# Edge-masked graph attention layer with a quantised gated feed-forward block

A Trainium2 kernel in raw Bass, and a series of changes to it. Each change is traced through the code, then its result is given.

The kernel normalises 384 rows of 1024 channels, runs attention over eight pairs of heads under an edge mask, applies an output projection and ends in a quantised gated feed-forward block. SP streams 56 weight chunks through a two-slot `stage`; ACT copies each of the first 52 into the high half of a four-slot `ring`, and the last four into `QT` and `AT`, and Pool subtracts to get the low half, so that fp32r matmuls can run as three passes. PE interleaves the projections, scores, transposed probabilities and weighted sums of neighbouring pairs in a function `pair`, in fixed PSUM banks. ACT and DVE evacuate those banks, ACT taking the high part and the exponentials, DVE the low part and the normalisation. All order between engines comes from counting semaphores such as `w_high`, `w_low`, `w_used`, `proj_high`, `proj_low`, `t_low` and `o_full`, several of which start above zero.

## The inputs

The reference program's inputs, by name, type and shape:

~~~text
x: float32 [384, 1024]
src: int32 [6528]
dst: int32 [6528]
edge_type_5: int32 [6528]
L0_gnn_edge_type_weights: float32 [4]
L0_gnn_wq: float32 [1024, 1024]
L0_gnn_bq: float32 [1024]
L0_gnn_wk: float32 [1024, 1024]
L0_gnn_bk: float32 [1024]
L0_gnn_wv: float32 [1024, 1024]
L0_gnn_bv: float32 [1024]
L0_gnn_wiq: float32 [1024, 1024]
L0_gnn_biq: float32 [1024]
L0_gnn_wik: float32 [1024, 1024]
L0_gnn_bik: float32 [1024]
L0_gnn_wiv: float32 [1024, 1024]
L0_gnn_biv: float32 [1024]
L0_gnn_wo: float32 [1024, 1024]
L0_gnn_bo: float32 [1024]
L0_ffn_clip_x: float32 [1]
L0_ffn_clip_down: float32 [1]
L0_ffn_w_gate: float32 [352, 1024]
L0_ffn_w_up: float32 [352, 1024]
L0_ffn_w_down: float32 [1024, 352]
~~~

## The kernel

This version passes the check below. Parts that the changes do not touch are left out, as marked.

~~~python
from contextlib import ExitStack
import concourse.bass as bass
from concourse import mybir
F32 = mybir.dt.float32
F32R = mybir.dt.float32r
BF16 = mybir.dt.bfloat16
F16 = mybir.dt.float16
I32 = mybir.dt.int32
ALU = mybir.AluOpType
ACT = mybir.ActivationFunctionType
X_AXIS = mybir.AxisListType.X
AXES = (X_AXIS, mybir.AxisListType.XY)
P = 128
N = 384
NT = N // P
C = 1024
KT = C // P
PAIRS = 8
D = 64
HC = C // 2
E = 6528
EPS = 7
EC = 8 * EPS
ONE_HOT = (7, 6)
I_F = 352
I_TILES = [(0, P), (P, P), (2 * P, I_F - 2 * P)]
IT = len(I_TILES)
RING = 4
STAGE = 2
CV, CIV, CQ, CK, CPAIR, CO = 0, 8, 16, 24, 32, 48
CHUNKS = 56
AHEAD = 2
MAGIC = 1.5 * 2.0 ** 23
NO_EDGE = -1e30
QMAX = 127.0
LN_EPS = 1e-5
SCALE = 1.0 / D ** 0.5
BIAS_V, BIAS_Q, BIAS_K, BIAS_IQ, BIAS_IK, BIAS_IV = (KT * i for i in range(6))
CODE_LOW = -108
def gnn_ffn(nc, x, weights, biases, bias_o, edge_cols, edge_rows, edge_w, clips,
            w_gate_up, w_down, key_rows, down_scale_row, out):
    with ExitStack() as ctx:
        def sb(name, shape, dt):
            return ctx.enter_context(nc.sbuf_tensor(name, shape, dt))
        def sem(name):
            return ctx.enter_context(nc.semaphore(name))
        X = sb("X", [P, NT, C], F32)
        XT = [sb(f"XT{i}", [P, KT, N], F32R) for i in range(2)]
        AT = [sb(f"AT{i}", [P, KT, N], F32R) for i in range(2)]
        QT = [sb(f"QT{i}", [P, KT, N], F32R) for i in range(2)]
        V2 = sb("V2", [P, NT, C], F32)
        stage = sb("stage", [P, STAGE, C], F32)
        ring = [sb(f"ring{i}", [P, RING, C], F32R) for i in range(2)]
        scratch = sb("scratch", [P, 3 * NT * N], F32)
        PT = [[sb(f"PT{h}{i}", [P, NT, N], F32R) for i in range(2)] for h in range(2)]
        QP = [[sb(f"QP{h}{i}", [P, N], F32R) for i in range(2)] for h in range(2)]
        KP = [sb(f"KP{i}", [P, N], F32R) for i in range(2)]
        VP = [sb(f"VP{i}", [P, NT, P], F32R) for i in range(2)]
        guT = sb("guT", [P, KT, 2 * I_F], BF16)
        wdT = sb("wdT", [P, IT, C], BF16)
        ident = sb("ident", [P, P], F32)
        wide = sb("wide", [P, 5 * P], BF16)
        tri = sb("tri", [P, P], BF16)
# ... lines 64 to 73 left out
        ew = sb("ew", [P, 8, 4], F32)
        clip = sb("clip", [P, 4, 2], F32)
        stats = sb("stats", [P, NT, 2, 6], F32)
        mv = sb("mv", [P, NT, 2], F32)
        rs = sb("rs", [P, 6, NT], F32)
        smx = sb("smx", [P, 4, 2 * NT], F32)
        wsc = sb("wsc", [P, 3, 2 * IT], F32)
        kinds = sb("kinds", [P, 4], F32)
        dsc = sb("dsc", [P, 4, KT], F32)
        ds_row = key_row[0:KT, :]
        gmx = sb("gmx", [P, 13], F32)
        nmean = sb("nmean", [P, NT], F32)
        PS = ctx.enter_context(nc.psum_tensor("PS", [P, 8, HC], F32))
        PROJ, TPOSE, SCORE, OUT = 0, 2, 4, 6
        ACC = 4
# ... lines 89 to 96 left out
        SM = [scratch[:, h * NT * N:(h + 1) * NT * N].rearrange("p (t n) -> p t n", t=NT) for h in range(2)]
# ... lines 98 to 110 left out
        WO, GATE, UP, DOWN, RED = (0, 4, 6), (0, 1, 2), (3, 6, 7), (0, 1, 2, 3, 6, 7), ((2, 3), (4, 5))
        def wo_chunk(c):
            if c < RING:
                return [ring[i][:, c, :] for i in range(2)]
            area, at_c = (QT, (c - RING) * C) if c < 7 else (AT, 0)
            return [area[i][:, :, :].rearrange("p k n -> p (k n)")[:, at_c:at_c + C] for i in range(2)]
        def xq_ps(b):
            return PS[:, 4 + b, :].bitcast(BF16)[:, 0:2 * N].rearrange("p (k n) -> p k n", k=2)
# ... lines 119 to 189 left out
        class Chain:
            def __init__(self, eng, s):
                self.eng, self.sem, self.n = eng, s, 0
            def link(self, ins):
                ins.then_inc(self.sem, 1)
                self.n = self.n + 1
            def join(self):
                self.eng.wait_ge(self.sem, self.n)
            def step(self, ins):
                self.link(ins)
                self.join()
        block = ctx.enter_context(nc.Block())
        @block.sync
        def _(sp):
            def load(c, slot):
                sp.dma_start(stage[:, slot, :], weights[bass.ds(c, 1), :, :].rearrange("c p n -> p (c n)")
                             ).then_inc(stage_in[slot], 16)
            def load_ffn(i, j):
                slot = j % 2
                sp.wait_ge(ffn_q, 4 * i + (j + 1))
                buf = 2 if (i, j) == (0, 1) else slot
                if j < IT:
                    sp.dma_start(gu_in[buf], w_gate_up[bass.ds(IT * i + j, 1), :, :].rearrange(
                        "s p (b n) -> p (s b) n", b=2)
                                 ).then_inc(ffn_in[slot], 16)
                sp.dma_start(dn_in[buf], w_down[bass.ds(4 * i + j, 1), :, :].rearrange("s p n -> p (s n)")
                             ).then_inc(ffn_in[slot], 16)
            for t in (0, 2):
                sp.dma_start(X[:, t, :], x[t * P:(t + 1) * P, :]).then_inc(x_in[t], 16)
            for c in range(STAGE):
                load(c, c)
            def chunks(first, last):
                with sp.Fori(first // 2, last // 2) as i:
                    for j in range(2):
                        sp.wait_ge(w_low, 2 * i + (j - 1))
                        load(2 * i + j, j)
            chunks(2, 4)
            sp.wait_ge(keys_made, 1)
            sp.dma_start(key_rows, key_row[:, :]).then_inc(keys_out, 16)
            sp.wait_ge(keys_out, 16)
            def keys_and_chunks(first, last):
                with sp.Fori(first, last) as i:
                    for j in range(2):
                        sp.wait_ge(key_used, 2 * i + (j + 1))
                        sp.dma_start(key_bc[:, j, :, :], key_rows[bass.ds((2 * i + j) * EPS, EPS), :].unsqueeze(0)
                                     .to_broadcast([P, EPS, P])).then_inc(key_in[j], 16)
                        sp.wait_ge(w_low, 2 * i + (j + 3))
                        load(2 * i + (j + 4), j)
            keys_and_chunks(0, 2)
            sp.wait_ge(t_full, KT)
            load_ffn(0, 0)
            keys_and_chunks(2, 3)
            load_ffn(0, 1)
            keys_and_chunks(3, 4)
            for s in range(2, 8):
                sp.wait_ge(w_low, s + 9)
                load(s + 10, s % STAGE)
                if s == 3:
                    sp.wait_ge(key_used, 8 + 2)
                load_ffn(s // 4, s % 4)
            chunks(18, 20)
            chunks(20, 38)
            sp.wait_ge(ds_made, 1)
            sp.dma_start(down_scale_row.rearrange("(s p) -> s p", p=P), ds_row[:, :]).then_inc(dsc_out, 16)
            chunks(38, CHUNKS)
            sp.wait_ge(dsc_out, 16)
            sp.wait_ge(w_low, CHUNKS - 1)
            sp.dma_start(ds_bc, down_scale_row.rearrange("(a n) -> a n", a=1).to_broadcast([P, C])
                         ).then_inc(dsbc_in, 16)
            for m in range(NT):
                for hf in range(2):
                    cs = slice(hf * HC, (hf + 1) * HC)
                    sp.wait_ge(y_out[hf], m + 1)
                    sp.dma_start(out[m * P:(m + 1) * P, cs], X[:, m, cs]).then_inc(out_done, 16)
            sp.wait_ge(out_done, 16 * 2 * NT)
        @block.gpsimd
        def _(pool):
            pool.memset(ident[:, :], 0.0).then_inc(consts, 1)
            pool.memset(wide[:, :], 0.0).then_inc(consts, 1)
            pool.memset(tri[:, :], 1.0).then_inc(consts, 1)
            pool.memset(ones[:, :], 1.0).then_inc(consts, 1)
# ... lines 271 to 281 left out
            pool.iota(code_e[:, :], pattern=[[4, EC]], base=CODE_LOW + 127,
                      channel_multiplier=0).then_inc(consts, 1)
            def low(c, slot):
                pool.wait_ge(w_high, c + 1)
                pool.tensor_tensor(ring[1][:, slot, :], stage[:, slot % STAGE, :],
                                   ring[0][:, slot, :].bitcast(F32), ALU.subtract).then_inc(w_low, 1)
            for c in range(CIV):
                low(c, c % RING)
# ... lines 290 to 292 left out
                if c >= 2:
                    m, hf = (c - 2) // 2, c % 2
                    cs = slice(hf * HC, (hf + 1) * HC)
                    pool.tensor_tensor(X[:, m, cs], X[:, m, cs], bo_bc[:, cs], ALU.add).then_inc(bo_added, 1)
            with pool.Fori(0, 6) as i:
                for j in range(4):
# ... lines 299 to 301 left out
            def spare_low(c):
                pool.wait_ge(w_high, c + 1)
                high, low_part = wo_chunk(c - CO)
                pool.tensor_tensor(low_part, stage[:, c % STAGE, :], high.bitcast(F32), ALU.subtract).then_inc(w_low, 1)
            def pair_v(u):
                pool.wait_ge(o_full, 2 * u + 1)
                pool.tensor_copy(VP[0][:, :, :], V2[:, :, bass.ds(u * P, P)]).then_inc(vp_high, 1)
                pool.wait_ge(vp_high, u + 1)
                pool.sem_inc(vp_seen, 1)
                pool.tensor_tensor(VP[1][:, :, :], V2[:, :, bass.ds(u * P, P)],
                                   VP[0][:, :, :].bitcast(F32), ALU.subtract).then_inc(vp_low, 1)
            pair_v(0)
            with pool.Fori(0, 3) as i:
                for b in range(2):
                    low(4 * i + (38 + 2 * b), (2 + 2 * b) % RING)
                    pair_v(2 * i + (b + 1))
                    low(4 * i + (39 + 2 * b), (3 + 2 * b) % RING)
            low(50, 2)
            low(51, 3)
            spare_low(52)
            pair_v(7)
            for c in range(53, CHUNKS):
                spare_low(c)
# ... lines 325 to 329 left out
        def _(act):
# ... lines 331 to 333 left out
            act.dma_start(edges[:, :, :], edge_cols).then_inc(edges_in, 16)
            act.dma_start(bias[:, :], biases).then_inc(small_in, 16)
            act.dma_start(ew[:, 0, :], edge_w.rearrange("(a n) -> a n", a=1).to_broadcast([P, 4])
                          ).then_inc(small_in, 16)
# ... lines 338 to 341 left out
            chain.step(act.activation(rs[:, 4, :], kinds[:, 0:NT], ACT.Sqrt))
            def high(c2, c, slot):
                act.wait_ge(stage_in[slot % STAGE], 16 * (c2 + 1))
                act.wait_ge(w_used, c + 1)
                act.activation(ring[0][:, slot, :], stage[:, slot % STAGE, :], ACT.Copy).then_inc(w_high, 1)
            def spare_high(c):
                act.wait_ge(stage_in[c % STAGE], 16 * (c // 2 + 1))
                act.wait_ge(w_used, RING + (CO if c == CHUNKS - 1 else CO - 1))
                act.activation(wo_chunk(c - CO)[0], stage[:, c % STAGE, :], ACT.Copy).then_inc(w_high, 1)
            def t_take(tau, bank, dst):
                act.wait_ge(t_full, tau + 1)
                act.activation(dst, PS[:, bank, 0:N], ACT.Copy).then_inc(t_high, 1)
            for m in range(NT):
# ... lines 355 to 360 left out
            def early(dst, chunk0, bias0):
                with act.Fori(0, 2) as i:
                    for j in range(4):
                        high(2 * i + ((chunk0 + AHEAD + j) // 2), 4 * i + (chunk0 + AHEAD + j), (j + AHEAD) % RING)
                        act.wait_ge(w_used, 4 * i + (RING + chunk0 + j + 1))
                        act.activation(dst[0][:, bass.ds(4 * i + j, 1), :].rearrange("p k n -> p (k n)"),
                                       PS[:, PROJ + j % 2, 0:N], ACT.Identity,
                                       bias=bias[:, bass.ds(4 * i + (bias0 + j), 1)]).then_inc(proj_high, 1)
            act.wait_ge(small_in, 3 * 16)
            early(AT, CV, BIAS_V)
            act.wait_ge(bo_added, 2 * NT)
            with act.Fori(0, 2) as i:
                for j in range(4):
                    high(2 * i + ((CIV + AHEAD + j) // 2), 4 * i + (CIV + AHEAD + j), (j + AHEAD) % RING)
                    if j == 3:
                        act.wait_ge(w_used, 4 * i + (RING + CIV + 4))
                        for m in range(NT):
                            act.activation(V2[:, m, bass.ds(i * HC, HC)], PS[:, ACC + m, :], ACT.Copy
# ... lines 379 to 387 left out
            chain.step(act.activation(ew[:, 2, :], ew[:, 1, :], ACT.Exp, scale=-1.0))
            act.activation(ew[:, 3, :], ew[:, 2, :], ACT.Ln, bias=1.0).then_inc(soft_in, 1)
            act.activation(clip[:, 1, :], clip[:, 0, :], ACT.Exp, scale=-1.0).then_inc(soft_in, 1)
            early(QT, CQ, BIAS_Q)
            early(AT, CK, BIAS_K)
            def q_high(t):
                act.wait_ge(w_used, 2 * t + (RING + CPAIR + 1))
                for h in range(2):
                    r = slice(h * D, h * D + D)
                    ins = act.activation(QP[h][0][r, :], PS[r, PROJ, 0:N], ACT.Identity,
                                         bias=bias[r, bass.ds(t + BIAS_IQ, 1)])
                ins.then_inc(proj_high, 1)
            def k_high(t):
                act.wait_ge(w_used, 2 * t + (RING + CPAIR + 2))
                act.activation(KP[0][:, :], PS[:, PROJ + 1, 0:N], ACT.Identity,
                               bias=bias[:, bass.ds(t + BIAS_IK, 1)]).then_inc(proj_high, 1)
            def exps(p, h):
                act.wait_ge(nb_ready, 2 * p + (h + 1))
                for m in range(NT):
                    ins = act.activation(SM[h][:, m, :], SM[h][:, m, :], ACT.Exp, scale=SCALE,
                                         bias=smx[:, 1, h * NT + m:h * NT + m + 1],
                                         accum_out=smx[:, 2, h * NT + m:h * NT + m + 1])
                ins.then_inc(exp_done, 1)
            def o_take(u, h):
                r = slice(h * D, h * D + D)
                act.wait_ge(o_full, 2 * u + (h + 2))
                act.activation(XT[0][r, bass.ds(u, 1), :].rearrange("p k n -> p (k n)"), PS[r, OUT + h, 0:N],
                               ACT.Identity, bias=bias[r, bass.ds(u + BIAS_IV, 1)]).then_inc(o_high, 1)
            def probs_high(u, first, last):
                for n in range(first, last):
                    t_take(6 * u + (8 + n), TPOSE + n % 2, PT[n // NT][0][:, n % NT, :])
# ... lines 419 to 421 left out
            k_high(0)
            high(18, 36, 0)
            exps(0, 0)
            q_high(1)
            exps(0, 1)
            probs_high(0, 0, 2)
            k_high(1)
            high(18, 37, 1)
            def pair(u, half, c, slot):
                probs_high(u, 2, 6)
                high(half, c, slot)
                o_take(u, 0)
                exps(u + 1, 0)
                q_high(u + 2)
                exps(u + 1, 1)
                probs_high(u + 1, 0, 2)
                o_take(u, 1)
                k_high(u + 2)
                high(half, c + 1, slot + 1)
            with act.Fori(0, 3) as i:
                for b in range(2):
                    pair(2 * i + b, 2 * i + (19 + b), 4 * i + (38 + 2 * b), (2 + 2 * b) % RING)
            high(25, 50, 2)
            probs_high(6, 2, 6)
            high(25, 51, 3)
            o_take(6, 0)
            spare_high(52)
            exps(7, 0)
            spare_high(53)
            exps(7, 1)
# ... lines 452 to 459 left out
            for m in range(NT):
                act.wait_ge(var_ready, NT + m + 1)
                act.activation(rs[:, 1, m:m + 1], rs[:, 0, m:m + 1], ACT.Sqrt).then_inc(root_ready, 1)
                act.activation(V2[:, m, :], X[:, m, :], ACT.Identity, bias=nmean[:, m:m + 1]).then_inc(centred, 1)
            chain.step(act.activation(rs[:, 4, :], kinds[:, 0:NT], ACT.Sigmoid))
            act.wait_ge(centred, NT)
            act.wait_ge(x_scaled, 1)
            for hf in range(2):
                for m in range(NT):
                    half = V2[:, m, hf * HC:(hf + 1) * HC]
                    act.activation(half, half, ACT.Copy, scale=rs[:, 5, m:m + 1]).then_inc(t_ready, 1)
            for k in range(KT // 2):
                act.wait_ge(xqt_full, k + 1)
                act.activation(xqT[:, 2 * k:2 * k + 2, :], xq_ps(k % 2), ACT.Copy).then_inc(xqt_evac, 1)
            act.wait_ge(scales_ready, 1)
            for i, (_, iw) in enumerate(I_TILES):
                act.wait_ge(gu_full, i + 1)
                act.activation(sig[0:iw, i, :], PS[0:iw, GATE[i], 0:N], ACT.Sigmoid,
                               scale=wsc[0:iw, 2, i:i + 1]).then_inc(sig_ready, 1)
            act.wait_ge(h_scale, 1)
            for i, (_, iw) in enumerate(I_TILES):
# ... lines 481 to 485 left out
        def _(pe):
# ... lines 487 to 490 left out
            for m in range(NT):
                pe.wait_ge(y_ready, m + 1)
                for k in range(KT):
                    ins = pe.transpose(PS[:, k, m * P:(m + 1) * P], V2[:, m, k * P:(k + 1) * P], ident[:, :])
                    if m == NT - 1:
                        ins.then_inc(t_full, 1)
            def passes(outs, lhs, rhs, start, stop):
                for n, (a, b) in enumerate(((0, 0), (0, 1), (1, 0))):
                    ins = pe.matmul(outs, lhs[a], rhs[b], start=start and n == 0, stop=stop and n == 2,
                                    skip_group_check=True)
                return ins
            def begin(c, a):
                pe.wait_ge(w_low, c + 1)
                if a is not None:
                    pe.wait_ge(proj_low, a + 1)
            def part(slot, bank, src, ks, after=None, turned=False):
                w = [ring[i][:, slot, :].rearrange("p (k o) -> p k o", k=KT) for i in range(2)]
                for k in ks:
                    if turned:
                        pe.wait_ge(t_low, k + 3)
                    ins = passes(PS[:, PROJ + bank, 0:N], [w[i][:, k, :] for i in range(2)],
                                 [src[i][:, k, :] for i in range(2)], k == 0, k == KT - 1)
                    if after and k < KT - 1:
                        after(k)
                return ins
            def finish(ins):
                ins.then_inc(w_used, 1)
            def project(c, a, slot, src):
                begin(c, a)
                finish(part(slot, slot % 2, src, range(KT)))
# ... lines 521 to 525 left out
            def ffn_turn(i, j):
                pe.wait_ge(ffn_q, 4 * i + (j + 3))
                pe.wait_ge(ffn_evac, 4 * i + (j + 1))
                if j < IT:
                    iw = I_TILES[j][1]
                    for k in range(KT):
                        pe.transpose(gu_ps[:, k, 0:iw], gu_q[0:iw, k // 4, k % 4 * P:(k % 4 + 1) * P], wide[0:iw, 2 * P:2 * P + iw])
                for t, (i0, iw) in enumerate(I_TILES):
                    ins = pe.transpose(dn_ps[0:iw, t, :], dn_q[:, i0:i0 + iw], wide[:, 2 * P:3 * P])
                ins.then_inc(ffn_full, 1)
            with pe.Fori(0, 2) as i:
                for j in range(4):
                    pe.wait_ge(w_low, 4 * i + (CIV + j + 1))
                    pe.wait_ge(proj_low, 2 * j + 4)
                    w = [ring[s][:, j, :].rearrange("p (k o) -> p k o", k=2) for s in range(2)]
                    for k2 in range(2):
# ... lines 542 to 551 left out
            for s in range(NT):
                pe.matmul(PS[:, ACC + s, 0:N], diag[:, :], wide[:, (2 - s) * P:(5 - s) * P], start=True, stop=False,
                          skip_group_check=True)
            def edge(e, slot):
                pe.wait_ge(oh_ready, e + 1)
                for s in range(NT):
                    ins = pe.matmul(PS[:, ACC + s, 0:N], onehot[:, slot, 0, s * P:(s + 1) * P],
                                    onehot[:, slot, 1, :], start=False, stop=False, skip_group_check=True)
                ins.then_inc(oh_used, 1)
# ... lines 561 to 571 left out
                    project(4 * i + (CK + j), 4 * i + (16 + j), j, XT)
            pe.wait_ge(ffn_evac, 8 + 1)
            pe.transpose(PS[0:KT, TPOSE, 0:P], dsc[:, 1, :], ident[:, :]).then_inc(ds_turned, 1)
            def score(p, m):
                for h in range(2):
                    pe.wait_ge(s_free, 6 * p + (2 * m + h + 1))
                    passes(PS[:, SCORE + h, 0:N], [QP[h][s][:, m * P:(m + 1) * P] for s in range(2)],
                           [KP[s][:, :] for s in range(2)], True, True).then_inc(s_full, 1)
            def turn_probs(u, h, m):
                if m == 0:
                    pe.wait_ge(p_ready, 2 * u + (h + 1))
                pe.wait_ge(t_low, 6 * u + (8 + 3 * h + m + 1))
                for n in range(NT):
                    ins = pe.transpose(PS[:, TPOSE + (h * NT + m) % 2, n * P:(n + 1) * P],
                                       SM[h][:, n, m * P:(m + 1) * P], ident[:, :])
                ins.then_inc(t_full, 1)
            def weigh(u, h):
                pe.wait_ge(vp_low, u + 1)
                pe.wait_ge(t_low, 6 * u + (8 + 3 * h + 3 + 2))
                pe.wait_ge(o_low, 2 * u + (h + 1))
                for m in range(NT):
                    ins = passes(PS[:, OUT + h, 0:N], [VP[s][:, m, :] for s in range(2)],
                                 [PT[h][s][:, m, :] for s in range(2)], m == 0, m == NT - 1)
                ins.then_inc(o_full, 1)
# ... lines 596 to 598 left out
            part(2, 0, QT, range(0, 4))
            pe.wait_ge(proj_low, 26 + 2)
            score(0, 0)
            part(2, 0, QT, range(4, 6))
# ... lines 603 to 610 left out
            def pair(u, c0, slot0):
                a0 = 2 * u + 28
                begin(c0, a0)
                part(slot0, 0, QT, range(0, 4))
                turn_probs(u, 0, 2)
                turn_probs(u, 1, 0)
                part(slot0, 0, QT, range(4, 6))
                turn_probs(u, 1, 1)
                turn_probs(u, 1, 2)
                finish(part(slot0, 0, QT, range(6, 8)))
                pe.wait_ge(proj_low, a0 + 2)
                score(u + 1, 0)
                weigh(u, 0)
                score(u + 1, 1)
                begin(c0 + 1, a0 + 1)
                part(slot0 + 1, 1, AT, range(0, 2))
                score(u + 1, 2)
                part(slot0 + 1, 1, AT, range(2, 6))
                weigh(u, 1)
                finish(part(slot0 + 1, 1, AT, range(6, 8)))
                turn_probs(u + 1, 0, 0)
                turn_probs(u + 1, 0, 1)
            with pe.Fori(0, 3) as i:
                for b in range(2):
                    pair(2 * i + b, 4 * i + (36 + 2 * b), 2 * b)
            def output(m, hf, j):
                w = [chunk[:, :].rearrange("p (k o) -> p k o", k=2) for chunk in wo_chunk(4 * hf + j)]
                if m == 0:
                    pe.wait_ge(w_low, CO + 4 * hf + j + 1)
                    pe.wait_ge(o_low, 4 * (j + 1) + 2)
                for k2 in range(2):
                    k = 2 * j + k2
                    ins = passes(PS[:, WO[m] + hf, :], [XT[i][:, k, m * P:(m + 1) * P] for i in range(2)],
                                 [w[i][:, k2, :] for i in range(2)], k == 0, k == KT - 1)
                if j == 3:
                    ins.then_inc(wo_full, 1)
            pe.wait_ge(proj_low, 42)
            output(0, 0, 0)
            turn_probs(6, 0, 2)
            turn_probs(6, 1, 0)
            score(7, 0)
            turn_probs(6, 1, 1)
            turn_probs(6, 1, 2)
            score(7, 1)
            weigh(6, 0)
            score(7, 2)
            weigh(6, 1)
            output(0, 0, 1)
            output(0, 0, 2)
            turn_probs(7, 0, 0)
            turn_probs(7, 0, 1)
            output(0, 1, 0)
            turn_probs(7, 0, 2)
            turn_probs(7, 1, 0)
            output(0, 1, 1)
            turn_probs(7, 1, 1)
            turn_probs(7, 1, 2)
            weigh(7, 0)
            output(0, 1, 2)
            weigh(7, 1)
            for m in range(NT):
                for hf in range(2):
                    for j in range(3 if m == 0 else 0, 4):
                        output(m, hf, j)
            def reduce_max(n):
                row, all_rows = RED[n]
                for i in range(3):
                    pe.wait_ge(red_t, 3 * n + i + 1)
                    ins = pe.transpose(PS[0:1, row, i * P:(i + 1) * P], gmx[:, 4 * n + i:4 * n + i + 1], ident[:, :])
                ins.then_inc(red_b, 1)
                pe.wait_ge(red_m, n + 1)
                pe.matmul(PS[:, all_rows, 0:1], ones[:, :], gmx[0:1, 8:9], start=True, stop=True).then_inc(red_b, 1)
            reduce_max(0)
            def turn_ints(k):
                pe.wait_ge(xq_ready, k // 2 * NT + NT)
                if k >= 2:
                    pe.wait_ge(xqt_evac, k - 1)
                for k2 in range(2):
                    for m in range(NT):
                        cs = slice((k % 2 * 2 + k2) * P, (k % 2 * 2 + k2 + 1) * P)
                        ins = pe.transpose(xq_ps(k % 2)[:, k2, m * P:(m + 1) * P], xq[k // 2][:, m, cs],
                                           wide[:, 2 * P:3 * P])
                ins.then_inc(xqt_full, 1)
            for hf in range(2):
                turn_ints(2 * hf)
                turn_ints(2 * hf + 1)
                pe.wait_ge(xqt_evac, 2 * hf + 2)
                for g in range(2):
                    for i, (i0, iw) in enumerate(I_TILES):
                        for k in range(4 * hf, 4 * hf + 4):
                            ins = pe.matmul(PS[0:iw, (GATE, UP)[g][i], 0:N], guT[:, k, g * I_F + i0:g * I_F + i0 + iw],
                                            xqT[:, k, :], start=(k == 0), stop=(k == KT - 1), skip_group_check=True)
                        if hf == 1:
                            ins.then_inc(gu_full, 1)
            reduce_max(1)
            for t in range(2 * NT):
                m, hf = t // 2, t % 2
                for i, (_, iw) in enumerate(I_TILES):
                    if t == 0:
                        pe.wait_ge(hq_ready, i + 1)
                    ins = pe.matmul(PS[:, DOWN[t], :], hq[0:iw, i, m * P:(m + 1) * P],
                                    wdT[0:iw, i, hf * HC:(hf + 1) * HC], start=(i == 0), stop=(i == IT - 1))
                ins.then_inc(d_full, 1)
        @block.vector
        def _(dve):
# ... lines 716 to 724 left out
            def moments(m):
                for g in range(2):
                    chain.link(dve.bn_stats(stats[:, m, g, :], X[:, m, g * HC:(g + 1) * HC]))
                chain.join()
                chain.step(dve.bn_aggr(mv[:, m, :], stats[:, m, :, :].rearrange("p a b -> p (a b)")))
                dve.tensor_scalar(rs[:, 0, m:m + 1], mv[:, m, 1:2], LN_EPS, None, ALU.add).then_inc(var_ready, 1)
            def norm(n, m):
                v, root, inv, two = (rs[:, c, m:m + 1] for c in range(4))
                dve.wait_ge(root_ready, NT * n + m + 1)
                chain.step(dve.reciprocal(inv, root))
                chain.step(dve.scalar_tensor_tensor(two, inv, v, root, ALU.mult, ALU.add))
                chain.step(dve.tensor_scalar(two, two, 0.5, None, ALU.mult))
                chain.step(dve.reciprocal(inv, two))
                dve.tensor_scalar(V2[:, m, :], X[:, m, :], mv[:, m, 0:1], inv,
                                  ALU.subtract, ALU.mult).then_inc(y_ready, 1)
            for m in range(NT):
                dve.wait_ge(x_in[m], 16)
# ... lines 742 to 746 left out
            dve.scalar_tensor_tensor(key_row[:, :], edge_row[:, 0, :], float(N), edge_row[:, 1, :],
                                     ALU.mult, ALU.add).then_inc(keys_made, 1)
            def t_rest(tau, bank, high, low):
                dve.wait_ge(t_high, tau + 1)
                dve.tensor_tensor(low, PS[:, bank, 0:N], high.bitcast(F32), ALU.subtract).then_inc(t_low, 1)
            for k in range(KT):
                t_rest(k, k, XT[0][:, k, :], XT[1][:, k, :])
            SRC, DST, KEY, TYP, NEG, VAL = range(6)
# ... lines 755 to 764 left out
            chain.link(dve.tensor_tensor(ecol[:, VAL, :], ecol[:, TYP, :], code_e[:, :].bitcast(F32), ALU.mult))
            chain.link(dve.tensor_copy(iota[:, :], iota_i))
            chain.link(dve.memset(gmx[:, 4:4 + IT], 0.0))
            dve.tensor_scalar(diag[:, :], ident[:, :], 1.75 * 2.0 ** (CODE_LOW - 4), None,
                              ALU.mult).then_inc(diag_ready, 1)
            for h in range(2):
                r = slice((1 - h) * D, (1 - h) * D + D)
                for s in range(2):
                    chain.link(dve.memset(QP[h][s][r, :].bitcast(F32), 0.0))
            def tile_low(a, k, b, dst, col):
                dve.wait_ge(proj_high, a + 1)
                at_k = [dst[s][:, bass.ds(k, 1), :].rearrange("p k n -> p (k n)") for s in range(2)]
                dve.scalar_tensor_tensor(at_k[1], PS[:, PROJ + b, 0:N], bias[:, bass.ds(col, 1)],
                                         at_k[0].bitcast(F32), ALU.add, ALU.subtract).then_inc(proj_low, 1)
            dve.wait_ge(small_in, 3 * 16)
            def to_ints(both, turned):
# ... lines 781 to 796 left out
            def later_edge(s, b, n):
                dve.wait_ge(key_in[b], n)
                cols = bass.ds(s * EPS, EPS) if not isinstance(s, int) else slice(s * EPS, (s + 1) * EPS)
                dve.wait_ge(key_used, s + 2)
                chain.step(dve.tensor_tensor(same[:, :, :], key_bc[:, b, :, :],
                                             ecol[:, KEY, cols].unsqueeze(2).to_broadcast([P, EPS, P]),
                                             ALU.is_equal))
                chain.step(dve.tensor_tensor(same[:, :, :], same[:, :, :],
                                             tri[:, :].unsqueeze(1).to_broadcast([P, EPS, P]), ALU.mult))
                dve.tensor_reduce(dup[:, cols], same[:, :, :], X_AXIS, ALU.max).then_inc(key_used, 1)
            def ffn_step(i, j):
                dve.wait_ge(ffn_in[j % 2], [64 * i + 32, 48 * i + 32, 64 * i + 64, 48 * i + 48][j])
                buf = 2 if (i, j) == (0, 1) else j % 2
                gu = [(gu_in[buf], gu_q, wsc, bass.ds(IT * i + j, 1))] if j < IT else []
                to_ints(gu + [(dn_in[buf], dn_q, dsc, bass.ds(4 * i + j, 1))], 4 * i + (j + 1))
# ... lines 812 to 830 left out
            def one_hot(first, before, n):
                for s in range(n):
                    e = first + s
                    dve.wait_ge(oh_used, before + (min(s, ONE_HOT[1] - 1) + 1 + EPS))
                    dve.tensor_scalar(onehot[:, s, 0, :], iota[:, :], ecol[:, SRC, bass.ds(e, 1)],
                                      ecol[:, VAL, bass.ds(e, 1)], ALU.is_equal, ALU.mult)
                    dve.tensor_scalar(onehot[:, s, 1, :], iota[:, :], ecol[:, DST, bass.ds(e, 1)],
                                      None, ALU.is_equal).then_inc(oh_ready, 1)
            def q_tile(s, b):
                tile_low(s + 8, s, b, QT, s + BIAS_Q)
            ROUND = sum(ONE_HOT)
# ... lines 842 to 868 left out
                chain.step(dve.tensor_tensor(mask, mask, SM[1], ALU.add))
            chain.n = base + 8
            dve.wait_ge(ds_turned, 1)
            dve.tensor_copy(ds_row[:, :], PS[0:KT, TPOSE, 0:P]).then_inc(ds_made, 1)
            def q_low(t):
                dve.wait_ge(proj_high, 2 * t + 25)
                for h in range(2):
                    r = slice(h * D, h * D + D)
                    ins = dve.scalar_tensor_tensor(QP[h][1][r, :], PS[r, PROJ, 0:N], bias[r, bass.ds(t + BIAS_IQ, 1)],
                                                   QP[h][0][r, :].bitcast(F32), ALU.add, ALU.subtract)
                ins.then_inc(proj_low, 1)
            def k_low(t):
                dve.wait_ge(proj_high, 2 * t + 26)
                dve.scalar_tensor_tensor(KP[1][:, :], PS[:, PROJ + 1, 0:N], bias[:, bass.ds(t + BIAS_IK, 1)],
                                         KP[0][:, :].bitcast(F32), ALU.add, ALU.subtract).then_inc(proj_low, 1)
            def masked(p, m):
                for h in range(2):
                    dve.wait_ge(s_full, 6 * p + (2 * m + h + 1))
                    dve.sem_inc(s_seen, 1)
                    dve.tensor_tensor_reduce(SM[h][:, m, :], PS[:, SCORE + h, 0:N], mask[:, m, :], 1.0, -3e38,
                                             ALU.add, ALU.max, smx[:, 0, h * NT + m:h * NT + m + 1]
                                             ).then_inc(s_free, 1)
            def negate(p):
                dve.wait_ge(s_free, 6 * p + (6 + 2))
                for h in range(2):
                    hs = slice(h * NT, (h + 1) * NT)
                    dve.tensor_scalar(smx[:, 1, hs], smx[:, 0, hs], -SCALE, None, ALU.mult).then_inc(nb_ready, 1)
            def normalise(p, h):
                hs = slice(h * NT, (h + 1) * NT)
                dve.wait_ge(exp_done, 2 * p + (h + 1))
                chain.step(dve.reciprocal(smx[:, 3, hs], smx[:, 2, hs]))
                for m in range(NT):
                    ins = dve.tensor_scalar(SM[h][:, m, :], SM[h][:, m, :], smx[:, 3, h * NT + m:h * NT + m + 1],
                                            None, ALU.mult)
                ins.then_inc(p_ready, 1)
            def o_rest(u, h):
                r = slice(h * D, h * D + D)
                at_u = [XT[s][r, bass.ds(u, 1), :].rearrange("p k n -> p (k n)") for s in range(2)]
                dve.wait_ge(o_high, 2 * u + (h + 1))
                dve.scalar_tensor_tensor(at_u[1], PS[r, OUT + h, 0:N], bias[r, bass.ds(u + BIAS_IV, 1)],
                                         at_u[0].bitcast(F32), ALU.add, ALU.subtract).then_inc(o_low, 1)
            q_low(0)
            k_low(0)
# ... lines 912 to 916 left out
            q_low(1)
            normalise(0, 1)
            def probs_low(u, first, last):
                for n in range(first, last):
                    t_rest(6 * u + (8 + n), TPOSE + n % 2, PT[n // NT][0][:, n % NT, :], PT[n // NT][1][:, n % NT, :])
            probs_low(0, 0, 2)
            k_low(1)
            def pair(u, proj=True):
                probs_low(u, 2, 6)
                masked(u + 1, 0)
                masked(u + 1, 1)
                masked(u + 1, 2)
                negate(u + 1)
                o_rest(u, 0)
                normalise(u + 1, 0)
                if proj:
                    q_low(u + 2)
                normalise(u + 1, 1)
                probs_low(u + 1, 0, 2)
                o_rest(u, 1)
                if proj:
                    k_low(u + 2)
            base = chain.n
            with dve.Fori(0, 3) as i:
                for b in range(2):
                    chain.n = 4 * i + (base + 2 * b)
                    pair(2 * i + b)
            chain.n = base + 12
# ... lines 945 to 948 left out
            def greatest(n):
                row, all_rows = RED[n]
                dve.wait_ge(red_b, 2 * n + 1)
                dve.tensor_reduce(gmx[0:1, 8:9], PS[0:1, row, 0:3 * P], X_AXIS, ALU.max).then_inc(red_m, 1)
                dve.wait_ge(red_b, 2 * n + 2)
                chain.step(dve.tensor_tensor(gmx[:, 9 + n:10 + n], PS[:, all_rows, 0:1], clip[:, 2, n:n + 1], ALU.mult))
            most, least, over, under = (smx[:, c, :] for c in range(4))
            for m in range(NT):
# ... lines 957 to 969 left out
                dve.tensor_scalar(nmean[:, m:m + 1], mean, -1.0, None, ALU.mult)
                dve.tensor_scalar(rs[:, 0, m:m + 1], mv[:, m, 1:2], LN_EPS, None, ALU.add).then_inc(var_ready, 1)
                if m == NT - 1:
                    chain.step(dve.tensor_reduce(least[:, t:t + 1], X[:, m, cs], X_AXIS, ALU.min))
# ... lines 974 to 988 left out
            dve.tensor_scalar(rs[:, 5, :], rs[:, 2, :], gmx[:, 11:12], None, ALU.mult).then_inc(x_scaled, 1)
            dve.tensor_scalar(wsc[:, 2, :], wsc[:, 1, :], gmx[:, 9:10], 2.0, ALU.mult, ALU.mult).then_inc(scales_ready, 1)
            def round_off(src, dst):
                chain.step(dve.tensor_scalar(src, src, QMAX, -QMAX - 1.0, ALU.min, ALU.max))
                return dve.tensor_scalar(dst, src, MAGIC, MAGIC, ALU.add, ALU.subtract)
# ... lines 994 to 1024 left out
NAMES = ["x", "weights", "biases", "bias_o", "edge_cols", "edge_rows", "edge_w", "clips",
# ... lines 1026 to 1030 left out
    def tiles(w):
        return np.asarray(w).reshape(KT, P, KT, P).transpose(0, 3, 2, 1).reshape(KT, P, C)
    def halves(w):
        return np.asarray(w).reshape(2, HC, 4, 2, P).transpose(0, 2, 4, 3, 1).reshape(8, P, C)
# ... lines 1035 to 1053 left out
def kernel(**inputs):
# ... lines 1055 to 1059 left out
    args = [nc.dram_tensor(f"in_{n}", arrays[f"in_{n}"].shape, mybir.dt.from_np(arrays[f"in_{n}"].dtype),
                           kind="ExternalInput").ap() for n in NAMES]
    key_rows = nc.dram_tensor("key_rows", (EC, P), F32, kind="Internal").ap()
    down_scale_row = nc.dram_tensor("down_scale_row", (C,), F32, kind="Internal").ap()
    out = nc.dram_tensor("out", (N, C), F32, kind="ExternalOutput").ap()
# ... lines 1065 to 1068 left out
~~~

## The check

Each version is built for the chip and then run in the instruction-level simulator with its race detector on. The run must end, and the outputs must be finite and agree with the reference within bounds. A version can fail by a data race (a PSUM bank conflict among them), a semaphore race, a deadlock, NaN or inf, wrong values, a read of memory that it has not written, or a refusal by the build. The simulator fills memory that was never written with NaN and refuses most reads of bytes that still belong to an earlier tile.

## Change 1, to the kernel above

~~~diff
--- before.py
+++ after.py
@@ -618,12 +618,13 @@
                 turn_probs(u, 1, 1)
                 turn_probs(u, 1, 2)
                 finish(part(slot0, 0, QT, range(6, 8)))
+                weigh(u, 0)
                 pe.wait_ge(proj_low, a0 + 2)
                 score(u + 1, 0)
-                weigh(u, 0)
+                begin(c0 + 1, a0 + 1)
+                part(slot0 + 1, 1, AT, range(0, 1))
                 score(u + 1, 1)
-                begin(c0 + 1, a0 + 1)
-                part(slot0 + 1, 1, AT, range(0, 2))
+                part(slot0 + 1, 1, AT, range(1, 2))
                 score(u + 1, 2)
                 part(slot0 + 1, 1, AT, range(2, 6))
                 weigh(u, 1)
@@ -644,18 +645,19 @@
                                  [w[i][:, k2, :] for i in range(2)], k == 0, k == KT - 1)
                 if j == 3:
                     ins.then_inc(wo_full, 1)
-            pe.wait_ge(proj_low, 42)
+            pe.wait_ge(proj_low, 39 + 2)
             output(0, 0, 0)
             turn_probs(6, 0, 2)
             turn_probs(6, 1, 0)
-            score(7, 0)
+            output(0, 0, 1)
             turn_probs(6, 1, 1)
             turn_probs(6, 1, 2)
+            weigh(6, 0)
+            pe.wait_ge(proj_low, 40 + 2)
+            score(7, 0)
             score(7, 1)
-            weigh(6, 0)
             score(7, 2)
             weigh(6, 1)
-            output(0, 0, 1)
             output(0, 0, 2)
             turn_probs(7, 0, 0)
             turn_probs(7, 0, 1)
~~~

The change moves weigh(u, 0) ahead of the scores, spreads the key projection between them, and reorders the tail around a split proj_low wait. Two things are to be checked: whether proj_low at 39 + 2 means q_low(7) has read bank PROJ before output(0, 0, 0) writes it, and whether the earlier waits in weigh and begin can be met by work not queued behind the later scores.

PE's `pair` runs for u from 0 to 5, so its last projections are those of tile 7. `proj_low` counts 24 early tiles and then `q_low` and `k_low` in turn, above a starting level of two: `pe.wait_ge(proj_low, 26 + 2)` awaits the 25th and 26th before `score(0, 0)`. `q_low(7)` is the 39th, and it follows `q_high(7)` through `proj_high` 39. At 39 + 2 both have read bank `PROJ`, so `output(0, 0, 0)` may write it. `score(7, 0)` still waits for `k_low(7)` through 40 + 2, and `output(0, 0, 1)` stands once.

`weigh(u, 0)` needs `pair_v(u)`, three results of `probs_low` for u and `o_rest(u - 1, 0)`. Pool's `pair_v(u)` waits for `weigh(u - 1, 1)`. DVE runs `probs_low(u, 2, 6)` before `masked(u + 1, 0)`, fed by `turn_probs(u, 0, 2)` issued above.

`begin(c0 + 1, a0 + 1)` needs `low` of chunk 2u + 37, whose `high` ACT issues ahead of its `pair(u)`. None of these waits on a later score, so every wait is met.

Verdict: it passes the check.

Result: the version passed the check.

## Change 2, to the kernel above

~~~diff
--- before.py
+++ after.py
@@ -644,13 +644,15 @@
                                  [w[i][:, k2, :] for i in range(2)], k == 0, k == KT - 1)
                 if j == 3:
                     ins.then_inc(wo_full, 1)
-            pe.wait_ge(proj_low, 42)
+            pe.wait_ge(proj_low, 39 + 2)
             output(0, 0, 0)
             turn_probs(6, 0, 2)
             turn_probs(6, 1, 0)
-            score(7, 0)
+            output(0, 0, 1)
             turn_probs(6, 1, 1)
             turn_probs(6, 1, 2)
+            pe.wait_ge(proj_low, 40 + 2)
+            score(7, 0)
             score(7, 1)
             weigh(6, 0)
             score(7, 2)
~~~

The change splits the tail's proj_low wait in two, inserts output(0, 0, 1) among the turn_probs(6, ...) calls and moves score(7, 0) later. Two things are to be checked: whether proj_low at 39 + 2 ensures that bank PROJ has been read before output(0, 0, 0) writes it, and whether each product of output(0, 0, j) enters bank WO[0] exactly once.

`proj_low` counts 24 early tiles and then `q_low` and `k_low` in turn, above a starting level of two, as `pe.wait_ge(proj_low, 26 + 2)` before `score(0, 0)` shows. `q_low(7)` is the 39th result and runs after `q_high(7)`, which it awaits through `proj_high` 39. At 39 + 2 both readers of bank `PROJ` are done, and `score(7, 0)` waits for `k_low(7)` at 40 + 2. This place holds.

`output(0, 0, j)` multiplies k = 2j and 2j + 1 into bank `WO[0]`, which is 0, with `start` true only at k == 0. The tail calls `output(0, 0, 0)`, then the inserted `output(0, 0, 1)`. After `weigh(6, 1)` the unchanged lines call `output(0, 0, 1)` and `output(0, 0, 2)`, and the last loop adds j = 3.

So j = 1 is called twice. The second call finds `w_low` at 50 and `o_low` at 10 already reached, and with `start` false its six passes add to the sum again. Rows 0 to 127, columns 0 to 511 carry the contribution of head pairs 2 and 3 doubled, and no ordering rule is broken.

Verdict: it gives wrong values.

Result: the version gave wrong values.

~~~text
output 0 (384, 1024): relative error 5.484e-02 (under 2e-2 is asked for); farthest at (64, 245): -1.444827914237976 for -0.7734026312828064
~~~

## Change 3, to the kernel above

~~~diff
--- before.py
+++ after.py
@@ -53,8 +53,10 @@
         ring = [sb(f"ring{i}", [P, RING, C], F32R) for i in range(2)]
         scratch = sb("scratch", [P, 3 * NT * N], F32)
         PT = [[sb(f"PT{h}{i}", [P, NT, N], F32R) for i in range(2)] for h in range(2)]
-        QP = [[sb(f"QP{h}{i}", [P, N], F32R) for i in range(2)] for h in range(2)]
-        KP = [sb(f"KP{i}", [P, N], F32R) for i in range(2)]
+        QP = [sb(f"QP{h}", [P, N], F32R) for h in range(2)]
+        KH = [sb(f"KH{h}", [P, N], F32R) for h in range(2)]
+        KL = [sb(f"KL{h}", [P, N], F32R) for h in range(2)]
+        ROWS = [slice(h * D, h * D + D) for h in range(2)]
         VP = [sb(f"VP{i}", [P, NT, P], F32R) for i in range(2)]
         guT = sb("guT", [P, KT, 2 * I_F], BF16)
         wdT = sb("wdT", [P, IT, C], BF16)
@@ -392,15 +394,17 @@
             early(AT, CK, BIAS_K)
             def q_high(t):
                 act.wait_ge(w_used, 2 * t + (RING + CPAIR + 1))
-                for h in range(2):
-                    r = slice(h * D, h * D + D)
-                    ins = act.activation(QP[h][0][r, :], PS[r, PROJ, 0:N], ACT.Identity,
+                for h, r in enumerate(ROWS):
+                    ins = act.activation(QP[h][r, :], PS[r, PROJ, 0:N], ACT.Identity,
                                          bias=bias[r, bass.ds(t + BIAS_IQ, 1)])
                 ins.then_inc(proj_high, 1)
             def k_high(t):
                 act.wait_ge(w_used, 2 * t + (RING + CPAIR + 2))
-                act.activation(KP[0][:, :], PS[:, PROJ + 1, 0:N], ACT.Identity,
-                               bias=bias[:, bass.ds(t + BIAS_IK, 1)]).then_inc(proj_high, 1)
+                for h, r in enumerate(ROWS):
+                    for to in (ROWS[1 - h], r):
+                        ins = act.activation(KH[h][to, :], PS[r, PROJ + 1, 0:N], ACT.Identity,
+                                             bias=bias[r, bass.ds(t + BIAS_IK, 1)])
+                ins.then_inc(proj_high, 1)
             def exps(p, h):
                 act.wait_ge(nb_ready, 2 * p + (h + 1))
                 for m in range(NT):
@@ -575,8 +579,10 @@
             def score(p, m):
                 for h in range(2):
                     pe.wait_ge(s_free, 6 * p + (2 * m + h + 1))
-                    passes(PS[:, SCORE + h, 0:N], [QP[h][s][:, m * P:(m + 1) * P] for s in range(2)],
-                           [KP[s][:, :] for s in range(2)], True, True).then_inc(s_full, 1)
+                    for k in (KH, KL):
+                        ins = pe.matmul(PS[:, SCORE + h, 0:N], QP[h][:, m * P:(m + 1) * P], k[h][:, :],
+                                        start=k is KH, stop=k is KL)
+                    ins.then_inc(s_full, 1)
             def turn_probs(u, h, m):
                 if m == 0:
                     pe.wait_ge(p_ready, 2 * u + (h + 1))
@@ -768,9 +774,7 @@
             dve.tensor_scalar(diag[:, :], ident[:, :], 1.75 * 2.0 ** (CODE_LOW - 4), None,
                               ALU.mult).then_inc(diag_ready, 1)
             for h in range(2):
-                r = slice((1 - h) * D, (1 - h) * D + D)
-                for s in range(2):
-                    chain.link(dve.memset(QP[h][s][r, :].bitcast(F32), 0.0))
+                chain.link(dve.memset(KL[h][ROWS[1 - h], :].bitcast(F32), 0.0))
             def tile_low(a, k, b, dst, col):
                 dve.wait_ge(proj_high, a + 1)
                 at_k = [dst[s][:, bass.ds(k, 1), :].rearrange("p k n -> p (k n)") for s in range(2)]
@@ -872,15 +876,17 @@
             dve.tensor_copy(ds_row[:, :], PS[0:KT, TPOSE, 0:P]).then_inc(ds_made, 1)
             def q_low(t):
                 dve.wait_ge(proj_high, 2 * t + 25)
-                for h in range(2):
-                    r = slice(h * D, h * D + D)
-                    ins = dve.scalar_tensor_tensor(QP[h][1][r, :], PS[r, PROJ, 0:N], bias[r, bass.ds(t + BIAS_IQ, 1)],
-                                                   QP[h][0][r, :].bitcast(F32), ALU.add, ALU.subtract)
+                for h, r in enumerate(ROWS):
+                    ins = dve.scalar_tensor_tensor(QP[h][ROWS[1 - h], :], PS[r, PROJ, 0:N],
+                                                   bias[r, bass.ds(t + BIAS_IQ, 1)],
+                                                   QP[h][r, :].bitcast(F32), ALU.add, ALU.subtract)
                 ins.then_inc(proj_low, 1)
             def k_low(t):
                 dve.wait_ge(proj_high, 2 * t + 26)
-                dve.scalar_tensor_tensor(KP[1][:, :], PS[:, PROJ + 1, 0:N], bias[:, bass.ds(t + BIAS_IK, 1)],
-                                         KP[0][:, :].bitcast(F32), ALU.add, ALU.subtract).then_inc(proj_low, 1)
+                for h, r in enumerate(ROWS):
+                    ins = dve.scalar_tensor_tensor(KL[h][r, :], PS[r, PROJ + 1, 0:N], bias[r, bass.ds(t + BIAS_IK, 1)],
+                                                   KH[h][r, :].bitcast(F32), ALU.add, ALU.subtract)
+                ins.then_inc(proj_low, 1)
             def masked(p, m):
                 for h in range(2):
                     dve.wait_ge(s_full, 6 * p + (2 * m + h + 1))
~~~

The change packs each head's high and low query parts into one QP tile, splits the keys into KH and KL, and computes scores with two matmuls instead of three. Two things are to be checked: whether the partition halves of QP, KH and KL pair up to the same three products, and whether the score matmuls form valid groups in the SCORE banks without skip_group_check.

For head h let r be `ROWS[h]`. `q_high` writes the high query to `QP[h][r, :]` and `q_low` writes the low query to `QP[h][ROWS[1 - h], :]`. `k_high` writes the high key to both halves of `KH[h]`. `k_low` writes the low key to `KL[h][r, :]`, and the memset zeroes the other half of `KL[h]`. Contracting over 128 partitions, `KH` gives high·high plus low·high, and `KL` gives high·low plus low·0. Those are the three products of `passes`.

`proj_high` still rises once per tile, on the last of the two activations in `q_high` and of the four in `k_high`. `k_high(u + 2)` waits for the `w_used` that follows `score(u + 1, 2)`, and `q_high(u + 2)` follows `exps(u + 1, 0)`, which waits through `negate(u + 1)` for all the scores of u + 1, so no tile is replaced while scores read it.

In bank `SCORE + h` the `KH` matmul has `start` true and `stop` false, and the `KL` matmul the reverse. They are adjacent on PE, on the same region, after the `s_free` wait. Groups that `part` leaves open lie in banks 0 and 1. `s_full` rises on the `KL` matmul, when the sum is complete.

Verdict: it passes the check.

Result: the version passed the check.

## Change 4, on top of change 3

This one passes the check and is taken as given; a later change starts from it.

~~~diff
--- before.py
+++ after.py
@@ -316,8 +316,8 @@
             with pool.Fori(0, 3) as i:
                 for b in range(2):
                     low(4 * i + (38 + 2 * b), (2 + 2 * b) % RING)
+                    low(4 * i + (39 + 2 * b), (3 + 2 * b) % RING)
                     pair_v(2 * i + (b + 1))
-                    low(4 * i + (39 + 2 * b), (3 + 2 * b) % RING)
             low(50, 2)
             low(51, 3)
             spare_low(52)
@@ -429,24 +429,26 @@
             q_high(1)
             exps(0, 1)
             probs_high(0, 0, 2)
-            k_high(1)
             high(18, 37, 1)
             def pair(u, half, c, slot):
-                probs_high(u, 2, 6)
+                probs_high(u, 2, 4)
+                k_high(u + 1)
+                probs_high(u, 4, 6)
                 high(half, c, slot)
                 o_take(u, 0)
+                high(half, c + 1, slot + 1)
                 exps(u + 1, 0)
                 q_high(u + 2)
                 exps(u + 1, 1)
                 probs_high(u + 1, 0, 2)
                 o_take(u, 1)
-                k_high(u + 2)
-                high(half, c + 1, slot + 1)
             with act.Fori(0, 3) as i:
                 for b in range(2):
                     pair(2 * i + b, 2 * i + (19 + b), 4 * i + (38 + 2 * b), (2 + 2 * b) % RING)
             high(25, 50, 2)
-            probs_high(6, 2, 6)
+            probs_high(6, 2, 4)
+            k_high(7)
+            probs_high(6, 4, 6)
             high(25, 51, 3)
             o_take(6, 0)
             spare_high(52)
@@ -624,12 +626,13 @@
                 turn_probs(u, 1, 1)
                 turn_probs(u, 1, 2)
                 finish(part(slot0, 0, QT, range(6, 8)))
+                weigh(u, 0)
                 pe.wait_ge(proj_low, a0 + 2)
                 score(u + 1, 0)
-                weigh(u, 0)
+                begin(c0 + 1, a0 + 1)
+                part(slot0 + 1, 1, AT, range(0, 1))
                 score(u + 1, 1)
-                begin(c0 + 1, a0 + 1)
-                part(slot0 + 1, 1, AT, range(0, 2))
+                part(slot0 + 1, 1, AT, range(1, 2))
                 score(u + 1, 2)
                 part(slot0 + 1, 1, AT, range(2, 6))
                 weigh(u, 1)
@@ -650,18 +653,19 @@
                                  [w[i][:, k2, :] for i in range(2)], k == 0, k == KT - 1)
                 if j == 3:
                     ins.then_inc(wo_full, 1)
-            pe.wait_ge(proj_low, 42)
+            pe.wait_ge(proj_low, 39 + 2)
             output(0, 0, 0)
             turn_probs(6, 0, 2)
             turn_probs(6, 1, 0)
-            score(7, 0)
+            output(0, 0, 1)
             turn_probs(6, 1, 1)
             turn_probs(6, 1, 2)
+            weigh(6, 0)
+            pe.wait_ge(proj_low, 40 + 2)
+            score(7, 0)
             score(7, 1)
-            weigh(6, 0)
             score(7, 2)
             weigh(6, 1)
-            output(0, 0, 1)
             output(0, 0, 2)
             turn_probs(7, 0, 0)
             turn_probs(7, 0, 1)
@@ -674,19 +678,28 @@
             weigh(7, 0)
             output(0, 1, 2)
             weigh(7, 1)
-            for m in range(NT):
+            output(1, 0, 0)
+            output(0, 0, 3)
+            output(0, 1, 3)
+            for m in range(1, NT):
                 for hf in range(2):
-                    for j in range(3 if m == 0 else 0, 4):
+                    for j in range(1 if (m, hf) == (1, 0) else 0, 4):
                         output(m, hf, j)
+            def keep_clock(n):
+                for _ in range(n):
+                    pe.matmul(PS[:, 0, 0:N], wide[:, 0:P], wide[:, 0:N], start=True, stop=True)
             def reduce_max(n):
                 row, all_rows = RED[n]
                 for i in range(3):
                     pe.wait_ge(red_t, 3 * n + i + 1)
                     ins = pe.transpose(PS[0:1, row, i * P:(i + 1) * P], gmx[:, 4 * n + i:4 * n + i + 1], ident[:, :])
+                    if n == 1 and i < 2:
+                        keep_clock(2)
                 ins.then_inc(red_b, 1)
                 pe.wait_ge(red_m, n + 1)
                 pe.matmul(PS[:, all_rows, 0:1], ones[:, :], gmx[0:1, 8:9], start=True, stop=True).then_inc(red_b, 1)
             reduce_max(0)
+            keep_clock(14)
             def turn_ints(k):
                 pe.wait_ge(xq_ready, k // 2 * NT + NT)
                 if k >= 2:
@@ -709,6 +722,7 @@
                         if hf == 1:
                             ins.then_inc(gu_full, 1)
             reduce_max(1)
+            keep_clock(8)
             for t in range(2 * NT):
                 m, hf = t // 2, t % 2
                 for i, (_, iw) in enumerate(I_TILES):
@@ -926,9 +940,10 @@
                 for n in range(first, last):
                     t_rest(6 * u + (8 + n), TPOSE + n % 2, PT[n // NT][0][:, n % NT, :], PT[n // NT][1][:, n % NT, :])
             probs_low(0, 0, 2)
-            k_low(1)
             def pair(u, proj=True):
-                probs_low(u, 2, 6)
+                probs_low(u, 2, 4)
+                k_low(u + 1)
+                probs_low(u, 4, 6)
                 masked(u + 1, 0)
                 masked(u + 1, 1)
                 masked(u + 1, 2)
@@ -940,8 +955,6 @@
                 normalise(u + 1, 1)
                 probs_low(u + 1, 0, 2)
                 o_rest(u, 1)
-                if proj:
-                    k_low(u + 2)
             base = chain.n
             with dve.Fori(0, 3) as i:
                 for b in range(2):
~~~

## Change 5, on top of change 3

~~~diff
--- before.py
+++ after.py
@@ -316,8 +316,8 @@
             with pool.Fori(0, 3) as i:
                 for b in range(2):
                     low(4 * i + (38 + 2 * b), (2 + 2 * b) % RING)
+                    low(4 * i + (39 + 2 * b), (3 + 2 * b) % RING)
                     pair_v(2 * i + (b + 1))
-                    low(4 * i + (39 + 2 * b), (3 + 2 * b) % RING)
             low(50, 2)
             low(51, 3)
             spare_low(52)
@@ -429,12 +429,14 @@
             q_high(1)
             exps(0, 1)
             probs_high(0, 0, 2)
-            k_high(1)
             high(18, 37, 1)
             def pair(u, half, c, slot):
-                probs_high(u, 2, 6)
+                probs_high(u, 2, 4)
+                k_high(u + 1)
+                probs_high(u, 4, 6)
                 high(half, c, slot)
                 o_take(u, 0)
+                high(half, c + 1, slot + 1)
                 exps(u + 1, 0)
                 q_high(u + 2)
                 exps(u + 1, 1)
@@ -624,12 +626,13 @@
                 turn_probs(u, 1, 1)
                 turn_probs(u, 1, 2)
                 finish(part(slot0, 0, QT, range(6, 8)))
+                weigh(u, 0)
                 pe.wait_ge(proj_low, a0 + 2)
                 score(u + 1, 0)
-                weigh(u, 0)
+                begin(c0 + 1, a0 + 1)
+                part(slot0 + 1, 1, AT, range(0, 1))
                 score(u + 1, 1)
-                begin(c0 + 1, a0 + 1)
-                part(slot0 + 1, 1, AT, range(0, 2))
+                part(slot0 + 1, 1, AT, range(1, 2))
                 score(u + 1, 2)
                 part(slot0 + 1, 1, AT, range(2, 6))
                 weigh(u, 1)
@@ -650,18 +653,19 @@
                                  [w[i][:, k2, :] for i in range(2)], k == 0, k == KT - 1)
                 if j == 3:
                     ins.then_inc(wo_full, 1)
-            pe.wait_ge(proj_low, 42)
+            pe.wait_ge(proj_low, 39 + 2)
             output(0, 0, 0)
             turn_probs(6, 0, 2)
             turn_probs(6, 1, 0)
-            score(7, 0)
+            output(0, 0, 1)
             turn_probs(6, 1, 1)
             turn_probs(6, 1, 2)
+            pe.wait_ge(proj_low, 40 + 2)
+            score(7, 0)
             score(7, 1)
             weigh(6, 0)
             score(7, 2)
             weigh(6, 1)
-            output(0, 0, 1)
             output(0, 0, 2)
             turn_probs(7, 0, 0)
             turn_probs(7, 0, 1)
@@ -926,9 +930,10 @@
                 for n in range(first, last):
                     t_rest(6 * u + (8 + n), TPOSE + n % 2, PT[n // NT][0][:, n % NT, :], PT[n // NT][1][:, n % NT, :])
             probs_low(0, 0, 2)
-            k_low(1)
             def pair(u, proj=True):
-                probs_low(u, 2, 6)
+                probs_low(u, 2, 4)
+                k_low(u + 1)
+                probs_low(u, 4, 6)
                 masked(u + 1, 0)
                 masked(u + 1, 1)
                 masked(u + 1, 2)
@@ -940,8 +945,6 @@
                 normalise(u + 1, 1)
                 probs_low(u + 1, 0, 2)
                 o_rest(u, 1)
-                if proj:
-                    k_low(u + 2)
             base = chain.n
             with dve.Fori(0, 3) as i:
                 for b in range(2):
~~~

The change inserts k_high(u + 1) and an earlier high(half, c + 1) into the ACT pair, moves k_low and low, and reorders the tensor engine's scores, weighs and tail. Two things are to be checked: whether k_high runs once per tile, so that proj_high matches the waits in q_low and k_low, and whether high runs once per chunk, so that w_high matches the waits in low.

In ACT's `pair` the new `k_high(u + 1)` joins the kept `k_high(u + 2)`, and the call before the loop is gone. Tile 1 is taken once, but tile 2 is taken at the end of `pair(0)` and again in `pair(1)`. That second taking brings `proj_high` to 31, the level `q_low(3)` waits for, before `q_high(3)` has run. This fault begins in `pair(1)`.

`high(half, c + 1, slot + 1)` also stands twice. In `pair(0)` it is chunk 39, read from `stage` slot 1. After the first call `w_high` is 40, so Pool's `low` of chunk 39, now ahead of `pair_v(1)`, brings `w_low` to 40. SP's `chunks(38, CHUNKS)` waits for 40 before loading chunk 41, which overwrites slot 1 and moves `stage_in[1]` from 320 to 336.

The second call waits for `16 * (c2 + 1)`, which is 320 with c2 = 19, and for a `w_used` level already met. Nothing orders its read of `stage` against the load of chunk 41. It closes `pair(0)`, so it is met ahead of the `k_high` fault.

Verdict: it fails with a data race.

Result: the version failed with a data race.

~~~text
RaceCondition: Single-core race (core 0)
READ(stage) without proper synchronization with prior op WRITE(stage) that updates stage_in1 to 336, but this READ only waited on stage_in1 >= 320. The prior op is SDMA packets on HWDGE queue of SP (qSPDynamicHW) engines 0,1,2,3,4,5,6,7,8,9,10,11,12,13,14,15 (#67 on engine 0).
Prior Instruction I-243 :  SP DMACopy out=[dt.float32@stage_set+1024:[[2048, 128], [1, 1024]], R64[SP_bcreg0_lo:SP_bcreg0_hi]] in=[dt.float32@in_weights_set:R[SP_tmp_241][[1024, 128], [1, 1024]], R64[SP_bcreg0_lo:SP_bcreg0_hi]] queue=qSPDynamicHW mode=Copy oob_is_err=True cce_op=AluOpType.bypass single_packet=False ant_dge_precooked=True  update:S[stage_in1]+=16
[cut]
~~~

## Change 6, on top of change 4

~~~diff
--- before.py
+++ after.py
@@ -721,6 +721,7 @@
                                             xqT[:, k, :], start=(k == 0), stop=(k == KT - 1), skip_group_check=True)
                         if hf == 1:
                             ins.then_inc(gu_full, 1)
+            keep_clock(6)
             reduce_max(1)
             keep_clock(8)
             for t in range(2 * NT):
~~~

The change adds six dummy matmuls through keep_clock(6) between the gate and up matmuls and reduce_max(1). Two things are to be checked: whether the gate result in PS bank GATE[0] has been read by all its consumers before keep_clock writes bank 0, and whether the first down matmul into DOWN[0] discards whatever the dummy matmuls left there.

`GATE[0]` is 0 and `keep_clock` writes `PS[:, 0, 0:N]`, the same bank over all partitions. ACT reads the gate result there in the Sigmoid into `sig`, after `scales_ready` 1 and `gu_full` 1. PE raises `gu_full` to 1 on the last `GATE[0]` matmul, runs the other five groups up to `gu_full` 6 and goes straight into `keep_clock(6)`.

PE's last wait before it is `pe.wait_ge(xqt_evac, 2 * hf + 2)`, 4 at hf = 1. ACT's fourth copy into `xqT` meets that, and this copy precedes the first Sigmoid on ACT's queue. PE waits on no `sig_ready`, so the dummy write and the Sigmoid's read of bank 0 are unordered. The Trainium skill's PSUM page says two engines in one bank and quadrant collide without arbitration, and the dummy matmul's `start=True` also overwrites the gate.

For the second place, `DOWN[0]` is 0 and the down matmul at t = 0 has `start=(i == 0)`, so leftovers are discarded. That place holds, but the unordered write comes before it.

Verdict: it fails with a data race.

Result: the version failed with a data race.

~~~text
PsumBankConflict: PSUM bank conflict (core 0): PE WRITE(PS) and the earlier Activation READ(PS) both use PSUM bank 0, partitions 0-31, and nothing orders them: the earlier instruction is Activation instruction #318 and engine PE is only synchronized with Activation instructions through #317. Two engines may not access one 2048-byte PSUM bank within the same 32-partition quadrant at the same time, reads included and whether or not their bytes overlap (here partitions 0-127 on Activation and 0-127 on PE): the bank is one single-ported RAM per partition and the hardware does not arbitrate. On trn2 the NEFF runs to completion and NRT reports TRAINIUM_NC_ERROR_TYPE_PSUM_COLLISION (NRT_EXEC_COMPLETED_WITH_ERR, code 1004), a colliding read can return corrupted data and a colliding Activation or DVE write is mostly dropped; measured for every pairing of a PE write, an Activation read or write and a DVE read or write in one block, clean across quadrants and across banks. Order the two with a semaphore wait, or put them on different banks. (neuron-cc's scheduler fences such pairs, in a pass concourse does not run; Tile serializes the accesses to each PSUM bank.)
[cut]
~~~
